# A change to a kernel

A Trainium2 kernel in raw Bass. Each change is traced through the code before it is run; then its result is given, and at the end why.

## The inputs

From the reference program:

~~~python
kernel_name = 'mk_decoder_postln_d2_seqx_r8_f2d658'
~~~

The reference program's inputs, by name, type and shape:

~~~text
x: float32 [4, 256, 256]
ctx_512: float32 [4, 256, 64]
L0_attn_slope_rate: float32 [16, 1, 1]
L0_attn_W_qkvu: float32 [1024, 256]
L0_attn_W_out: float32 [256, 256]
L0_xattn_W_k: float32 [64, 64]
L0_xattn_b_k: float32 [64]
L0_xattn_ln_gamma: float32 [256]
L0_xattn_ln_beta: float32 [256]
L0_ffn_W_router: float32 [256, 8]
L0_ffn_W_gate: float32 [256, 688]
L0_ffn_W_up: float32 [256, 688]
L0_ffn_W_down: float32 [688, 256]
L0_ffn_sA_gate: float32 [256, 8]
L0_ffn_sB_gate: float32 [8, 688]
L0_ffn_sA_up: float32 [256, 8]
L0_ffn_sB_up: float32 [8, 688]
L0_ffn_sA_down: float32 [688, 8]
L0_ffn_sB_down: float32 [8, 256]
L0_ffn_A_gate: float32 [8, 256, 8]
L0_ffn_B_gate: float32 [8, 8, 688]
L0_ffn_A_up: float32 [8, 256, 8]
L0_ffn_B_up: float32 [8, 8, 688]
L0_ffn_A_down: float32 [8, 688, 8]
L0_ffn_B_down: float32 [8, 8, 256]
L0_ffn_expert_bias: float32 [8]
L1_attn_w_norm: float32 [256]
L1_attn_W_in: float32 [256, 1024]
L1_attn_conv_w: float32 [4, 512]
L1_attn_conv_b: float32 [512]
L1_attn_W_xp: float32 [512, 160]
L1_attn_W_dt: float32 [128, 512]
L1_attn_b_dt: float32 [512]
L1_attn_A_log: float32 [512, 16]
L1_attn_D: float32 [512]
L1_attn_W_out: float32 [512, 256]
L1_ffn_router_w: float32 [16, 256]
L1_ffn_w_gate: float32 [16, 256, 176]
L1_ffn_w_up: float32 [16, 256, 176]
L1_ffn_w_down: float32 [16, 176, 256]
L1_ffn_sh_gate: float32 [256, 704]
L1_ffn_sh_up: float32 [256, 704]
L1_ffn_sh_down: float32 [704, 256]
L1_ffn_sh_gate_w: float32 [256, 1]
~~~

## The kernel

This version passes the check below. Parts that the changes do not touch are left out, as marked.

~~~python
from contextlib import ExitStack
import concourse.bass as bass
from concourse import mybir
F32 = mybir.dt.float32
BF16 = mybir.dt.bfloat16
ALU = mybir.AluOpType
ACT = mybir.ActivationFunctionType
AX_X = mybir.AxisListType.X
P = 128
B, S, D = 4, 256, 256
TT, KT = S // P, D // P
H0, HD0 = 16, 16
CD = 64
E0, RANK, DFF = 8, 8, 688
E0S = E0 + 1
LR = E0S * RANK
MT0 = -(-DFF // P)
DI, NS, DTR, NCONV = 512, 16, 128, 4
DT = DI // P
NK = NS // 2
NSTEP = 2 * NK
HQ, HKV, HD1 = 32, 8, 8
HG = HQ // HKV
E1, TOP1, IE, ISH = 16, 4, 176, 704
MTE = E1 * IE // P
MTS = -(-ISH // P)
MT1 = MTE + MTS
MW_RING = 5
NEG = -1e30
HW = 48
C_IDENT, C_DIST, C_CAUSAL, C_HEADMASK, C_PARTID, C_END = 0, 128, 384, 640, 648, 680
V_WN, V_CW, V_CB, V_BDT, V_D, V_ALOG, V_BK, V_BCS, V_END = 0, 2, 18, 22, 26, 30, 94, 95, 96
R_GAMMA, R_BETA, R_BK, R_EB, R_SLOPE, R_END = 0, 256, 512, 576, 584, 600
PAIRS = [f"at{i}" for i in range(H0 // 2)]
FFN_G = [f"fg{m}" for m in range(MT0)]
STEPS = [f"s{n}" for n in range(NSTEP)]
BMAX = [f"bm{i}" for i in range(HQ // 2)]
BG = [f"bg{g}{c}" for g in range(HKV) for c in "ab"]
BE = [f"be{m}" for m in range(MT1)]
FRONT = (["load", "qkv"] + PAIRS + ["oa", "ob", "xa", "xb", "xc", "xd", "fa1", "fa2", "fa3"] + FFN_G +
         ["fd1", "fd2", "fd3", "m1", "m2", "m3", "m4", "m5", "d1", "d2", "d3", "d4"] + STEPS + ["u1", "u2"])
BACK = ["bq1", "bq2", "bq3"] + BMAX + BG + ["ba1", "ba2", "br1", "br2", "br3"] + BE + ["bout"]
AFTER = {"load": 2, "qkv": 1, "at0": 1, "at1": 1, "at2": 2, "at3": 2, "at5": 3, "at6": 2, "at7": 3, "oa": 2, "ob":
         2, "xa": 1, "xb": 2, "xc": 4, "xd": 3, "fa1": 1, "fa2": 1, "fa3": 2, "fg0": 1, "fg1": 1, "fg2": 1, "fg3":
         1, "fg4": 1, "fg5": 2, "fd1": 1, "fd2": 1, "fd3": 1, "m1": 1, "m2": 2, "m5": 2, "d1": 1, "d2": 2, "d3": 2,
         "d4": 1, "s0": 1, "s1": 1, "s2": 1, "s3": 1, "s4": 1, "s5": 1, "s6": 1, "s7": 1, "s8": 1, "s9": 1, "s11":
         2, "s15": 1}
AFTER_PE = {"load": 2, "qkv": 1, "at0": 1, "at1": 2, "at2": 2, "at3": 1, "at5": 3, "at6": 2, "at7": 3, "oa": 2,
            "ob": 2, "xa": 1, "xb": 2, "xc": 4, "xd": 3, "fa1": 2, "fa3": 2, "fg0": 1, "fg1": 1, "fg2": 1, "fg3": 1,
            "fg4": 1, "fg5": 2, "fd1": 1, "fd2": 1, "fd3": 1, "m1": 1, "m2": 2, "m5": 2, "d1": 1, "d2": 2, "d3": 2,
            "d4": 1, "s0": 1, "s1": 1, "s2": 1, "s3": 1, "s4": 1, "s5": 1, "s6": 1, "s7": 1, "s8": 1, "s9": 1,
            "s10": 1, "s11": 1, "s15": 1}
AFTER_DVE = {"load": 2, "qkv": 1, "at0": 1, "at1": 1, "at2": 2, "at3": 2, "at5": 3, "at6": 2, "at7": 3, "oa": 2,
             "ob": 2, "xa": 1, "xb": 2, "xc": 4, "xd": 3, "fa1": 1, "fa2": 1, "fa3": 2, "fg0": 1, "fg1": 1, "fg2":
             1, "fg3": 1, "fg4": 1, "fg5": 2, "fd1": 1, "fd2": 1, "fd3": 1, "m1": 1, "m2": 2, "m5": 2, "d1": 1,
             "d2": 2, "d3": 2, "d4": 1, "s0": 1, "s1": 1, "s2": 1, "s3": 1, "s4": 1, "s5": 1, "s6": 1, "s7": 1,
             "s8": 1, "s9": 1, "s11": 2, "s15": 1}
def merged(after):
    assert sum(after.values()) == len(BACK)
    back, out = iter(BACK), []
    for ph in FRONT:
        out += [("F", ph)] + [("B", next(back)) for _ in range(after.get(ph, 0))]
    return out
class Steps:
    def __init__(self, sem, known, ahead):
        self.sem, self.known, self.ahead = sem, known, ahead
        self.number, self.count, self.seen = {}, 0, 0
        self.total = known["total"] if known else 1
        self.base = self.total * ahead
    def begin(self):
        if self.count:
            assert self.count == self.seen or not self.seen
            self.seen = self.count
        self.count = 0
    def step(self, name=None):
        self.count += 1
        if name is not None:
            self.number[name] = self.count
        return self.sem
    def at(self, name, b):
        number = self.known["number"][name] if self.known else 1
        return self.sem, b * self.total + (number + self.base)
    def last(self, b):
        return self.sem, b * self.total + (self.count + self.base)
    def end(self, b):
        return self.sem, b * self.total + (self.total + self.base)
def build(nc, ins, out, known):
    ctx = ExitStack()
    with ctx:
        def sb(name, shape, dt=F32):
            return ctx.enter_context(nc.sbuf_tensor(name, shape, dt))
        def sem(name):
            return ctx.enter_context(nc.semaphore(name))
        FA = E0 + 2 * LR
        FDN = D + LR
# ... lines 96 to 120 left out
        ident_bf = sb("ident_bf", [P, P], BF16)
# ... lines 122 to 138 left out
        xa = sb("xa", [P, TT, D])
        xb = sb("xb", [P, TT, D])
# ... lines 141 to 162 left out
        A_RING = 6
# ... lines 164 to 179 left out
        CW = S + NCONV - 1
        xc = arena[:, 4608:4608 + DT * CW].rearrange("p (d n) -> p d n", d=DT)
        acc = arena[:, 5664:6688]
        th_c = arena[:, 6688:7712]
# ... lines 184 to 190 left out
        yz = arena[:, 8192:9216].rearrange("p (d n) -> p d n", d=DT)
        dtr, bct, bcr = arena[:, 9216:9472], arena[0:32, 9472:9728], arena[0:32, 9728:9984]
        bcm = arena[0:32, 9984:10112].bitcast(BF16)
        x4 = sb("x4", [P, TT, D])
        x5 = sb("x5", [P, TT, D])
        xq = sb("xq", [P, TT, D])
        c_tok = sb("c_tok", [P, TT, CD])
        kr = sb("kr", [P, TT, CD])
        v32 = sb("v32", [P, TT, HKV, 32])
        big = sb("big", [P, 4096], BF16)
        q_sl = big[:, 0:4096].rearrange("p (t h n) -> p (t h) n", t=TT, h=HQ)
        q_tr = big[:, 0:4096].rearrange("p (t h n) -> p t h n", t=TT, h=HQ // 2)
        k_tok = sb("k_tok", [P, TT, HKV, P], BF16)
        k_sl = k_tok[:, :, :, :].rearrange("p t g (v w) -> p (t g) v w", v=2)
        probs = big[:, :].bitcast(F32).rearrange("p (r n) -> p r n", r=4)
        q_t = sb("q_t", [P, HQ // 2, S], BF16)
        k_t = sb("k_t", [P, HKV, S], BF16)
        ao = q_t[:, :, :].rearrange("p h t -> p (h t)").bitcast(F32).rearrange("p (g t) -> p g t", g=HKV)
        nmx = sb("nmx", [P, TT, 2, HQ // 2])
        nmb = sb("nmb", [P, TT, HQ], BF16)
        nm_t = sb("nm_t", [HQ, S], BF16)
        rec = sb("rec", [P, 4, 16])
        st6b = sb("st6b", [P, TT, 6])
        mvb = sb("mvb", [P, TT, 2])
        veb = sb("veb", [P, TT])
        rsb = sb("rsb", [P, TT])
        smb = sb("smb", [P, 16])
        lg1 = sb("lg1", [P, TT, E1 + 1])
        pr1 = sb("pr1", [P, TT, E1 + 8])
        rp1 = sb("rp1", [P, TT, E1 + 8])
        v81 = sb("v81", [P, TT, 8])
        tr1 = sb("tr1", [P, TT, 8])
        cb = sb("cb", [P, TT, 32])
        cbr = sb("cbr", [P, TT, 32])
        cp = sb("cp", [P, TT, 96], BF16)
        c_t = sb("c_t", [P, S], BF16)
        crs = ao[:, 0:4, :].rearrange("p (r m) n -> p r m n", r=2)
        thg, hraw = ao[:, 4:6, :], ao[:, 6:8, :]
        spare = sb("spare", [P, (KT + 3) * S])
        x5t = spare[:, 0:KT * S].rearrange("p (k t) -> p k t", k=KT)
        hid1 = spare[:, KT * S:(KT + 3) * S].rearrange("p (r t) -> p r t", r=3)
        F = [ctx.enter_context(nc.psum_tensor(f"F{i}", [P, 512], F32)) for i in range(4)]
        K = [ctx.enter_context(nc.psum_tensor(f"B{i}", [P, 512], F32)) for i in range(4)]
        def two(bank):
            return bank[:, :].rearrange("p (t n) -> p t n", t=2)
        def halfword(bank):
            return bank[:, :].bitcast(BF16)
        names = ["pe_front", "act_front", "dve_front", "pool_front", "pe_back", "act_back", "dve_back", "pool_back"]
        steps = {n: Steps(sem(n), known.get(n), n.endswith("back")) for n in names}
        pf, af, df, gf, pb, ab, db, gb = (steps[n] for n in names)
        consts_in = sem("consts_in")
        weights_in = sem("weights_in")
        l0_in, f_in = sem("l0_in"), sem("f_in")
        x_in = sem("x_in")
        c_in = sem("c_in")
        mw_in = [sem(f"mw_in{i}") for i in range(MW_RING)]
        nm_in = sem("nm_in")
        out_done = sem("out_done")
        init = sem("init")
        expand_filled = sem("expand_filled")
        init_v = sem("init_v")
        init_a = sem("init_a")
        N_INIT, N_INIT_V, N_INIT_A = 14, 6, 17
        ORDER, ORDER_PE, ORDER_DVE = merged(AFTER), merged(AFTER_PE), merged(AFTER_DVE)
        block = ctx.enter_context(nc.Block())
        def run(eng, front, back, begin_f, begin_b, order):
            def fresh():
                for n in begin_f + begin_b:
                    n.begin()
            for ph in FRONT:
                front(0, ph)
            with eng.Fori(1, B) as b:
                fresh()
                for stream, ph in order:
                    (front if stream == "F" else back)(b if stream == "F" else b - 1, ph)
            fresh()
            for ph in BACK:
                back(B - 1, ph)
            fresh()
        def head(n):
            q, j = divmod(n, 4)
            return 8 * (q // 2) + 2 * j + q % 2
        def later(b):
            return not (isinstance(b, int) and b == 0)
        @block.sync
        def _(sp):
            sp.dma_start(arena[:, 0:C_END], ins["consts"]).then_inc(consts_in, 16)
            sp.dma_start(rows[:, :], ins["rows"]).then_inc(consts_in, 16)
            sp.dma_start(vec[:, :], ins["vec"]).then_inc(consts_in, 16)
            sp.dma_start(wk[:, :], ins["wk"]).then_inc(consts_in, 16)
            def load(b):
                row = bass.ds(b, 1)
                sp.dma_start(w_l0, ins["w_l0"]).then_inc(l0_in, 16)
                sp.dma_start(x_tok[:, :, :], ins["x_tok"][row].rearrange("o p t n -> p (o t) n")).then_inc(x_in, 16)
                sp.dma_start(x_t[:, :, :], ins["x_t"][row].rearrange("o p t n -> p (o t) n")).then_inc(x_in, 16)
                sp.dma_start(ctx_t[:, :], ins["ctx_t"][row].rearrange("o p n -> (o p) n")).then_inc(x_in, 16)
            def front(b, ph):
                if ph == "ob":
                    sp.wait_ge(*pf.at("wo", b))
                    sp.dma_start(w_f, ins["w_f"]).then_inc(f_in, 16)
                    if later(b):
                        sp.wait_ge(*gf.at("k_split", b - 1))
                    sp.dma_start(c_tok[:, :, :], ins["c_tok"][bass.ds(b, 1)].rearrange("o p t n -> p (o t) n"))\
                        .then_inc(c_in, 16)
                if ph == "m5" and not (isinstance(b, int) and b == B - 1):
                    sp.wait_ge(*pf.at("down", b))
                    sp.wait_ge(*df.at("x_tok_read", b))
                    load(b + 1)
            def back(b, ph):
                if ph == "bq1":
                    sp.wait_ge(*pb.at(f"down{MT1 - 1}", b - 1))
                    for m in range(MW_RING):
                        sp.dma_start(mw[:, m, :], ins["w_moe"][m]).then_inc(mw_in[m], 16)
                if ph == "bg0a":
                    sp.wait_ge(*ab.at("nm_t", b))
                    for v in range(2):
                        sp.dma_start(q_t[64 * v + HW:64 * v + HW + 1, :, :], nm_t[HQ // 2 * v:HQ // 2 * v + HQ // 2, :])\
                            .then_inc(nm_in, 16)
                if ph in BE and BE.index(ph) + MW_RING < MT1:
                    m = BE.index(ph)
                    sp.wait_ge(*pb.at(f"down{m}", b))
                    sp.dma_start(mw[:, m % MW_RING, :], ins["w_moe"][m + MW_RING])\
                        .then_inc(mw_in[m % MW_RING], 16)
                if ph == "bout":
                    sp.wait_ge(*db.at("y", b))
                    sp.dma_start(out[bass.ds(b, 1)].rearrange("o (t p) n -> p (o t) n", p=P), x5[:, :, :])\
                        .then_inc(out_done, 16)
            load(0)
            sp.dma_start(w_lb[:, :], ins["w_lb"]).then_inc(weights_in, 16)
            sp.dma_start(w_m[:, :], ins["w_m"]).then_inc(weights_in, 16)
            sp.dma_start(wr1[:, :, :], ins["wr1"]).then_inc(weights_in, 16)
            for ph in FRONT:
                front(0, ph)
            with sp.Fori(1, B - 1) as b:
                for stream, ph in ORDER:
                    (front if stream == "F" else back)(b if stream == "F" else b - 1, ph)
            for stream, ph in ORDER:
                (front if stream == "F" else back)(B - 1 if stream == "F" else B - 2, ph)
            for ph in BACK:
                back(B - 1, ph)
            sp.wait_ge(out_done, 16 * B)
        @block.gpsimd
        def _(pool):
# ... lines 334 to 350 left out
            for i, s_ in enumerate((pb, gb, db, ab)):
                g.memset(x4[:, 0, i:i + 1], 0.0).then_inc(s_.sem, s_.total)
            def fill_expand():
                g.memset(expand[:, :], 0.5).then_inc(expand_filled, 1)
# ... lines 355 to 367 left out
            def settle():
                g.tensor_tensor(idle_g[:, :], ones[:, :], ones[:, :], ALU.mult).then_inc(gf.step(), 1)
            def rsqrt(dst, src, wait, steps_, name):
                pool.wait_ge(*wait)
                g.tensor_tensor(dst[:, :], src[:, :], minus_half[:, :], ALU.pow).then_inc(steps_.step(name), 1)
# ... lines 373 to 385 left out
            def front(b, ph):
# ... lines 387 to 409 left out
                if ph == "m2":
# ... lines 411 to 413 left out
                    settle()
                    g.memset(q_sl[:, :, HW:], 0.0).then_inc(gf.step("zero_q"), 1)
                    g.tensor_copy(v32[:, :, :, 0:HD1], c_tok[:, :, :].rearrange("p t (g d) -> p t g d", d=HD1))\
                        .then_inc(gf.step("v32"), 1)
# ... lines 418 to 421 left out
                    def slot(j):
                        return k_sl[:, :, :, 8 * j:8 * j + 8]
# ... lines 424 to 455 left out
        def _(act):
# ... lines 457 to 460 left out
            for h in range(H0):
                a.activation(decay[:, h, :], arena[:, C_DIST:C_DIST + S], ACT.Exp,
                             scale=rows[:, R_SLOPE + h:R_SLOPE + h + 1]).then_inc(init_a, 1)
            def copy(dst, src, steps_, name, **kw):
                a.activation(dst, src, ACT.Copy, **kw).then_inc(steps_.step(name), 1)
            def front(b, ph):
# ... lines 467 to 500 left out
                if ph == "xd":
                    act.wait_ge(*df.at("nmx", b))
                    for t in range(TT):
                        a.activation(ee[:, t, :], en[:, t, :], ACT.Exp, bias=small[:, t:t + 1],
# ... lines 505 to 538 left out
                if ph in ("m4", "m5"):
                    i = ("m4", "m5").index(ph)
                    act.wait_ge(*df.at(f"conv{i}", b))
                    half = slice(512 * i, 512 * i + 512)
                    a.activation(th_u[:, half], acc[:, half], ACT.Tanh, scale=0.5).then_inc(af.step(f"th_u{i}"), 1)
                if ph == "m4":
                    for i in range(2):
# ... lines 546 to 551 left out
                if ph == "d2":
# ... lines 553 to 559 left out
                    act.wait_ge(*pf.at("bct", b))
                    copy(bct[:, :], F[2][0:32, 0:S], af, "bct", scale=vec[0:32, V_BCS:V_BCS + 1])
                    act.wait_ge(*af.last(b))
                    a.activation(e1, e1, ACT.Exp, scale=-1.0).then_inc(af.step("e1"), 1)
# ... lines 564 to 568 left out
                if ph == "d4":
# ... lines 570 to 572 left out
                    for bank in F[0:2]:
                        a.activation(two(bank)[:, :, 0:1].rearrange("p t o -> p (t o)"), minus_half[:, :], ACT.Copy,
                                     scale=0.0).then_inc(af.step(), 1)
                    act.wait_ge(*df.at("delta", b))
                    scan_decay(b, 0)
                if ph in STEPS[:-1]:
                    scan_decay(b, STEPS.index(ph) + 1)
            def scan_decay(b, n):
                dp, k = divmod(n, NK)
                for i in range(2):
                    if n >= 1:
                        act.wait_ge(*df.at(f"scan{n - 1}_{i}", b))
                    d = 2 * dp + i
                    for s in range(2):
                        j = d * NS + 2 * k + s
                        ins_ = a.activation(two(F[i])[:, s, 1:S], delta[:, d, 1:S], ACT.Exp, scale=a_neg[:, j:j + 1])
                    ins_.then_inc(af.step(f"dA{n}_{i}"), 1)
            def replicate(b, k):
                act.wait_ge(*pf.at(f"rep{k}", b))
                copy(b_rep[:, k, :], F[(k + 1) % 4][:, :], af, f"rep{k}")
            def back(b, ph):
                if ph == "bq1":
                    act.wait_ge(*pb.at("kt0", b))
                    copy(k_t[:, 0:4, :].rearrange("p g t -> p (g t)"), halfword(K[0]), ab, "kt0")
                if ph == "bq2":
                    act.wait_ge(*gf.at("zero_q", b))
                    act.wait_ge(*df.at("x4", b))
                    xf = x4[:, :, :].rearrange("p t (h d) -> p (t h) d", d=HD1)
                    qf = xq[:, :, :].rearrange("p t (h d) -> p (t h) d", d=HD1)
                    copy(q_sl[:, :, 0:8], xf, ab, "qh")
                    act.wait_ge(*db.at("qr", b))
                    copy(q_sl[:, :, 16:24], qf, ab, "qm")
                    act.wait_ge(*db.at("qr2", b))
                    copy(q_sl[:, :, 40:48], qf, ab, "ql")
                if ph == "bq3":
                    for i in (0, 2):
                        act.wait_ge(*pb.at(f"qt{i}", b))
                        copy(q_t[:, 4 * i:4 * i + 4, :].rearrange("p h t -> p (h t)"), halfword(K[i]), ab, f"qt{i}")
                if ph in BG:
                    gi, half = divmod(BG.index(ph), 2)
                    if gi == 0 and half == 0:
                        act.wait_ge(*pb.at("nm_t", b))
                        copy(nm_t[:, :], halfword(K[2])[0:HQ, 0:S], ab, "nm_t")
                    for j in (2 * half, 2 * half + 1):
                        m = 4 * gi + j
                        act.wait_ge(*pb.at(f"sT{m}", b))
                        if gi >= 1:
                            act.wait_ge(*pb.at(f"av{gi - 1}" if half else f"avh{gi - 1}", b))
                        a.activation(probs[:, m % 4, :], K[m % 2][:, :], ACT.Exp).then_inc(ab.step(f"p{m}"), 1)
                if ph == "br1":
                    act.wait_ge(*pb.at("x5t", b))
                    copy(x5t[:, :, :], two(K[0]), ab, "x5t")
                if ph == "br2":
                    act.wait_ge(*pb.at("lg", b))
                    copy(lg1[:, :, :], two(K[1])[:, :, 0:E1 + 1], ab, "lg1")
                    act.wait_ge(*db.at("nm1", b))
                    for t in range(TT):
                        a.activation(pr1[:, t, 0:E1], lg1[:, t, 0:E1], ACT.Exp, bias=smb[:, t:t + 1],
                                     accum_out=smb[:, 2 + t:3 + t]).then_inc(ab.step(f"pr{t}"), 1)
                    a.activation(smb[:, 4:6], lg1[:, :, E1:E1 + 1].rearrange("p t o -> p (t o)"), ACT.Tanh, scale=0.5)\
                        .then_inc(ab.step("tsg"), 1)
                if ph == "br3":
                    act.wait_ge(*pb.at("c_t", b))
                    copy(c_t[0:96, :], halfword(K[2])[0:96, 0:S], ab, "c_t")
                if ph in BE:
                    m = BE.index(ph)
                    p = m // 2
                    act.wait_ge(*pb.at(f"gu{m}", b))
# ... lines 641 to 644 left out
                    if m % 2 == 0:
                        act.wait_ge(*pb.at(f"cr{p}", b))
                        if p >= 2:
                            act.wait_ge(*gb.at(f"hid{2 * p - 3}", b))
                        copy(crs[:, p % 2, :, :], two(K[2]), ab, f"cr{p}")
            run(act, front, back, [af], [ab], ORDER)
        @block.tensor
        def _(pe):
            t_ = nc.tensor
            def mm(dst, lhsT, rhs, start, stop):
                return t_.matmul(dst, lhsT, rhs, start=start, stop=stop, skip_group_check=True)
            def turn(bank, src, steps_, name):
                for k in range(KT):
                    for t in range(TT):
                        last = t_.transpose(bank[:, k * S + t * P:k * S + t * P + P], src[:, t, k * P:k * P + P],
                                            ident[:, :])
                last.then_inc(steps_.step(name), 1)
            def project(bank, w, cols, src, steps_, name):
                for i, c in enumerate(cols):
                    for k in range(KT):
                        last = mm(bank[:, i * S:i * S + S], w[:, k, c:c + P], src[:, k, :], k == 0, k == KT - 1)
                last.then_inc(steps_.step(name), 1)
            def linear_av(b, q):
                f, par = q // 2, q % 2
                for s in range(TT):
                    for j in range(4):
                        r = (4 * q + j) % A_RING
                        w = att[:, r, 0:S] if s == 0 else att[:, r, S:S + P]
                        last = t_.matmul(F[3][32 * j:32 * j + 32, f * S + s * P:f * S + S],
                                         vz[:, s, 8 * f + 2 * j + par, :], w,
                                         start=(par == 0 and s == 0), stop=(par == 1 and s == 1),
                                         skip_group_check=True)
                last.then_inc(pf.step(f"av{q}"), 1)
            def spread(bank, j, name):
                for s in range(2):
                    last = mm(bank[:, s * S:s * S + S], pick[:, j + s:j + s + 1].to_broadcast([P, P]), bcp[:, :],
                              True, True)
                last.then_inc(pf.step(name), 1)
            def replicate(b, k):
                if k == 0:
                    pe.wait_ge(*df.at("bcp", b))
                    pe.wait_ge(*af.at("bct", b))
                if k >= 4:
                    pe.wait_ge(*af.at(f"rep{k - 4}", b))
                spread(F[(k + 1) % 4], 2 * k, f"rep{k}")
            def spread_c(b, n):
                if n == 0:
                    pe.wait_ge(*af.at("rep5", b))
                else:
                    pe.wait_ge(*df.at(f"hc{n - 1}", b))
                spread(F[2], NS + 2 * (n % NK), f"c{n}")
            def gate_up(m):
                for u, w in enumerate((wgate, wup)):
                    for k in range(KT):
                        mm(F[3 * (m % 2)][:, u * S:u * S + S], w[:, k, m * P:m * P + P], xt[:, k, :],
                           k == 0 and u == 0, False)
            def down0(m):
                for t in range(TT):
                    last = mm(F[1 + t][:, 0:FDN], hid0[:, m, t * P:t * P + P], wdown[:, m, :],
                              m == 0, m == MT0 - 1)
                return last
            def sum_states(b, n):
                dp, k = divmod(n, NK)
                if n == 0:
                    pe.wait_ge(*af.at(f"rep{NK - 1}", b))
                if n == NK:
                    pe.wait_ge(*df.at("y_read0", b))
                pe.wait_ge(*df.at(f"hc{n}", b))
                for i in range(2):
                    for s in range(2):
                        last = mm(F[3][:, i * S:i * S + S], ident[:, :], hb[:, n % 4, i, s * S:s * S + S],
                                  k == 0 and i == 0 and s == 0, k == NK - 1 and s == 1)
                last.then_inc(pf.step(f"y{n}"), 1)
            def scan_out(b, i):
                pe.wait_ge(*df.at(f"yz{i}", b))
                for d in (2 * i, 2 * i + 1):
                    for t in range(TT):
                        last = mm(F[0][:, t * D:t * D + D], yz[:, d, t * P:t * P + P], wmo[:, d, :],
                                  d == 0 and t == 0, d == DT - 1)
                return last
            def front(b, ph):
# ... lines 726 to 765 left out
                if ph == "oa":
# ... lines 767 to 774 left out
                    last.then_inc(pf.step("kv_tok"), 1)
                    mm(F[1][0:CD, 0:S], wk[:, :], ctx_t[:, :], True, True).then_inc(pf.step("kv_t"), 1)
                if ph == "ob":
                    pe.wait_ge(*df.at("kv", b))
# ... lines 779 to 884 left out
                if ph in STEPS:
                    n = STEPS.index(ph)
                    spread_c(b, n)
                    if n >= 1:
# ... lines 889 to 897 left out
            def attend(b, g, t):
                if t == 0 and g >= 2:
                    pe.wait_ge(*db.at(f"ao{g - 2}", b))
                for j in range(4):
                    i, v = divmod(j, 2)
                    m = 4 * g + 2 * t + v
                    pe.wait_ge(*ab.at(f"p{m}", b))
                    last = t_.matmul(K[2 + g % 2][32 * j:32 * j + 32, 0:S], v32[:, t, g, :],
                                     probs[:, m % 4, i * S:i * S + S], start=(t == 0), stop=(t == TT - 1),
                                     skip_group_check=True)
                last.then_inc(pb.step(f"av{g}" if t == TT - 1 else f"avh{g}"), 1)
            def expert_down(b, m):
                pe.wait_ge(*gb.at(f"hid{m}", b))
                for t in range(TT):
                    last = mm(K[3][:, t * D:t * D + D], hid1[:, m % 3, t * P:t * P + P],
                              mw[:, m % MW_RING, 2 * D:3 * D],
                              m == 0 and t == 0, m == MT1 - 1)
                last.then_inc(pb.step(f"down{m}"), 1)
            def back(b, ph):
                if ph in ("bq1", "bq3"):
                    if ph == "bq1":
                        pe.wait_ge(*db.end(b - 1))
                        pe.wait_ge(*gf.at("k_split", b))
                    else:
                        pe.wait_ge(*db.at("qsl", b))
                        pe.wait_ge(*ab.at("ql", b))
                    name, src, banks = ("kt", k_tok, 2) if ph == "bq1" else ("qt", q_tr, 4)
                    for i in range(banks):
                        hw = halfword(K[i])
                        for h in range(4):
                            for t in range(TT):
                                last = t_.transpose(hw[:, h * S + t * P:h * S + t * P + P],
                                                    src[:, t, 4 * i + h, :], ident_bf[:, :])
                        last.then_inc(pb.step(f"{name}{i}"), 1)
                if ph in BMAX:
                    n = BMAX.index(ph)
                    g, s = divmod(n, 2)
                    if n == 0:
                        pe.wait_ge(*ab.at("qt2", b))
                        pe.wait_ge(*db.at("qt3", b))
                    if n >= 2:
                        pe.wait_ge(*db.at(f"mx{n - 2}", b))
                    for i in range(2):
                        for v in range(2):
                            r = slice(64 * v, 64 * v + HW)
                            last = mm(K[2 * (n % 2) + v][:, i * S:i * S + S], q_t[r, 2 * g + i, s * P:s * P + P],
                                      k_t[r, g, :], True, True)
                    last.then_inc(pb.step(f"ms{n}"), 1)
                if ph in BG:
                    g, t = divmod(BG.index(ph), 2)
                    if g == 0 and t == 0:
                        pe.wait_ge(*db.at("nmb", b))
                        hw = halfword(K[2])
                        for i in range(TT):
                            last = t_.transpose(hw[0:32, i * P:i * P + P], nmb[:, i, :], ident_bf[:, :])
                        last.then_inc(pb.step("nm_t"), 1)
                        pe.wait_ge(nm_in, b * 32 + 32)
                    for v in range(2):
                        m = 4 * g + 2 * t + v
                        r = slice(64 * v, 64 * v + HW + 1)
                        if m >= 2:
                            pe.wait_ge(*ab.at(f"p{m - 2}", b))
                        mm(K[m % 2][:, :], k_t[r, g, t * P:t * P + P],
                           q_t[r, 2 * g:2 * g + 2, :].rearrange("p h t -> p (h t)"), True, True)\
                            .then_inc(pb.step(f"sT{m}"), 1)
                    if t == 1:
                        attend(b, g, 0)
                    elif g >= 1:
                        attend(b, g - 1, 1)
                if ph == "ba1":
                    attend(b, HKV - 1, 1)
                if ph == "ba2":
                    for i in range(4):
                        s, half = divmod(i, 2)
                        if i == 0:
                            pe.wait_ge(*db.at("ao7", b))
                        for g in range(4):
                            last = t_.transpose(K[i][:, g * P:g * P + P], ao[:, 4 * half + g, s * P:s * P + P],
                                                ident[:, :])
                        last.then_inc(pb.step(f"ot{i}"), 1)
                if ph == "br1":
                    pe.wait_ge(*db.at("x5", b))
                    turn(K[0], x5, pb, "x5t")
                if ph == "br2":
                    pe.wait_ge(*ab.at("x5t", b))
                    for t in range(TT):
                        for k in range(KT):
                            last = mm(two(K[1])[:, t, 0:E1 + 1], x5t[:, k, t * P:t * P + P], wr1[:, k, :],
                                      k == 0, k == KT - 1)
                    last.then_inc(pb.step("lg"), 1)
                if ph == "br3":
                    pe.wait_ge(*db.at("cp", b))
                    hw = halfword(K[2])
                    for t in range(TT):
                        last = t_.transpose(hw[0:96, t * P:t * P + P], cp[:, t, :], ident_bf[:, :])
                    last.then_inc(pb.step("c_t"), 1)
                if ph in BE:
                    m = BE.index(ph)
                    p, slot = m // 2, m % MW_RING
                    pe.wait_ge(mw_in[slot], b * (len(range(slot, MT1, MW_RING)) * 16) + (m // MW_RING) * 16 + 16)
                    if m >= 2:
                        pe.wait_ge(*db.at(f"gu{m - 2}", b))
# ... lines 1000 to 1018 left out
        def _(dve):
            v = nc.vector
            dve.wait_ge(consts_in, 64)
            v.tensor_copy(ident[:, :], arena[:, C_IDENT:C_IDENT + P]).then_inc(init_v, 1)
            v.tensor_copy(ident_bf[:, :], arena[:, C_IDENT:C_IDENT + P]).then_inc(init_v, 1)
            v.tensor_scalar(headmask[:, :], arena[:, C_HEADMASK:C_HEADMASK + 8], 0.25, None, ALU.mult)\
                .then_inc(init_v, 1)
# ... lines 1026 to 1034 left out
            def own(steps_, b):
                dve.wait_ge(*steps_.last(b))
            def settle():
                v.memset(idle_v[:, :], 0.0)
# ... lines 1039 to 1053 left out
            def ln_front(b, dst, name, mark):
                layernorm(b, xp, dst, df, gf, name, st6, mv, ve, rs)
                df.number[mark] = df.count
            def top(bi, v8, tr, rp, k, width, steps_, b):
                settle()
                for t in range(TT):
                    v.max(v8[:, t, :], bi[:, t, 0:width]).then_inc(steps_.step(), 1)
                own(steps_, b)
                v.tensor_copy(tr[:, :, 0:k], v8[:, :, 0:k]).then_inc(steps_.step(), 1)
                own(steps_, b)
                settle()
                for t in range(TT):
                    v.match_replace(rp[:, t, :], tr[:, t, :], bi[:, t, :], 2 * NEG).then_inc(steps_.step(), 1)
                own(steps_, b)
            def front(b, ph):
# ... lines 1069 to 1109 left out
                if ph == "xc":
                    dve.wait_ge(*pf.at("sim", b))
                    for t in range(TT):
                        v.bn_stats(st6[:, t, :], two(F[1])[:, t, :]).then_inc(df.step(), 1)
                    own(df, b)
                    settle()
# ... lines 1116 to 1130 left out
                    own(df, b)
                    v.tensor_reduce(small[:, 0:2], en, AX_X, ALU.max, negate=True).then_inc(df.step("nmx"), 1)
                if ph == "xd":
                    dve.wait_ge(*af.at("ex1", b))
# ... lines 1135 to 1140 left out
                if ph == "fa2":
# ... lines 1142 to 1151 left out
                    own(df, b)
                    v.tensor_reduce(small[:, 0:2], sc0[:, :, :], AX_X, ALU.add).then_inc(df.step(), 1)
                    own(df, b)
                    v.tensor_scalar(small[:, 2:4], small[:, 0:2], 1e-8, None, ALU.add).then_inc(df.step(), 1)
# ... lines 1156 to 1183 left out
                if ph == "fd3":
                    dve.wait_ge(*pf.at("down2", b))
                    for t in range(TT):
                        v.tensor_tensor(xp[:, t, :], F[1 + t][:, 0:D], xb[:, t, :], ALU.add).then_inc(df.step(), 1)
                    ln_front(b, xa, "ln3", "x3")
                if ph == "m1":
                    v.memset(xc[:, :, 0:NCONV - 1], 0.0).then_inc(df.step(), 1)
                    dve.wait_ge(*af.at("sq1", b))
                    v.tensor_scalar(ve[:, :], small[:, 4:6], 1.0 / D, 1e-5, ALU.mult, ALU.add)\
# ... lines 1193 to 1197 left out
                if ph == "m4":
                    for i in range(2):
                        dve.wait_ge(*af.at(f"xc{i}", b))
                        for k in range(NCONV):
                            if k:
# ... lines 1203 to 1264 left out
                if ph == "u2":
                    xpf, xaf = (x[:, :, :].rearrange("p t n -> p (t n)") for x in (xp, xa))
                    v.tensor_scalar(xpf, xaf, 2.0, None, ALU.mult).then_inc(df.step(), 1)
                    own(df, b)
# ... lines 1269 to 1271 left out
            def conv_silu(b, i):
                dve.wait_ge(*af.at(f"th_u{i}", b))
                half = slice(512 * i, 512 * i + 512)
                v.scalar_tensor_tensor(u2[:, 2 * i:2 * i + 2, :].rearrange("p d t -> p (d t)"), th_u[:, half], 1.0,
                                       acc[:, half], ALU.add, ALU.mult).then_inc(df.step(f"u2_{i}"), 1)
            def gated_output(b, i):
                dve.wait_ge(*pf.at(f"y{NK * i + NK - 1}", b))
                for d in (2 * i, 2 * i + 1):
                    v.scalar_tensor_tensor(yz[:, d, :], u2[:, d, :], d_half[:, d:d + 1],
                                           two(F[3])[:, d % 2, :], ALU.mult, ALU.add)\
                        .then_inc(df.step(f"y_read{i}"), 1)
                own(df, b)
                y_ = yz[:, 2 * i:2 * i + 2, :]
                v.tensor_tensor(y_, y_, sres[:, 2 * i:2 * i + 2, :], ALU.mult).then_inc(df.step(f"yz{i}"), 1)
            def back(b, ph):
                x4f, xqf, x5f = (x[:, :, :].rearrange("p t n -> p (t n)") for x in (x4, xq, x5))
                if ph == "bq1":
                    dve.wait_ge(*pb.at("kt1", b))
                    v.tensor_copy(k_t[:, 4:8, :].rearrange("p g t -> p (g t)"), halfword(K[1]))\
                        .then_inc(db.step("kt1"), 1)
                if ph == "bq3":
                    for i in (1, 3):
                        dve.wait_ge(*pb.at(f"qt{i}", b))
                        v.tensor_copy(q_t[:, 4 * i:4 * i + 4, :].rearrange("p h t -> p (h t)"), halfword(K[i]))\
                            .then_inc(db.step(f"qt{i}"), 1)
                if ph == "bq2":
                    qr = xq[:, :, :].rearrange("p t (h d) -> p (t h) d", d=HD1)
                    xf = x4[:, :, :].rearrange("p t (h d) -> p (t h) d", d=HD1)
                    dve.wait_ge(*ab.at("qh", b))
                    v.tensor_tensor(qr, xf, q_sl[:, :, 0:8], ALU.subtract).then_inc(db.step("qr"), 1)
                    v.tensor_copy(q_sl[:, :, 8:16], q_sl[:, :, 0:8]).then_inc(db.step(), 1)
                    v.tensor_copy(q_sl[:, :, 32:40], q_sl[:, :, 0:8]).then_inc(db.step(), 1)
                    dve.wait_ge(*ab.at("qm", b))
                    v.tensor_tensor(qr, qr, q_sl[:, :, 16:24], ALU.subtract).then_inc(db.step("qr2"), 1)
                    v.tensor_copy(q_sl[:, :, 24:32], q_sl[:, :, 16:24]).then_inc(db.step("qsl"), 1)
                if ph in BMAX:
                    n = BMAX.index(ph)
                    g, s = divmod(n, 2)
                    dve.wait_ge(*pb.at(f"ms{n}", b))
                    for i in range(2):
                        v.tensor_reduce(nmx[:, s, i, 2 * g:2 * g + 2], two(K[2 * (n % 2) + i]), AX_X, ALU.max,
                                        negate=True).then_inc(db.step(f"mx{n}"), 1)
                    if ph == BMAX[-1]:
                        own(db, b)
                        v.tensor_copy(nmb[:, :, :], nmx[:, :, :, :].rearrange("p t v h -> p t (v h)"))\
                            .then_inc(db.step("nmb"), 1)
                if ph in BG or ph == "ba1":
                    g = BG.index(ph) // 2 - 1 if ph in BG else HKV - 1
                    if g >= 0 and (ph == "ba1" or ph.endswith("a")):
                        dve.wait_ge(*pb.at(f"av{g}", b))
                        v.tensor_copy(ao[:, g, :], K[2 + g % 2][:, 0:S]).then_inc(db.step(f"ao{g}"), 1)
                if ph == "ba2":
                    for i in range(4):
                        s, half = divmod(i, 2)
                        dve.wait_ge(*pb.at(f"ot{i}", b))
                        o = K[i][:, :].rearrange("p (h c) -> p h c", c=32)
                        v.reciprocal(rec[:, i, :], o[:, :, HD1:HD1 + 1].rearrange("p h o -> p (h o)"))\
                            .then_inc(db.step(), 1)
                        own(db, b)
                        v.tensor_tensor(xq[:, s, half * P:half * P + P].rearrange("p (h d) -> p h d", d=HD1),
                                        o[:, :, 0:HD1], rec[:, i, :].unsqueeze(2).to_broadcast([P, 16, HD1]),
                                        ALU.mult).then_inc(db.step(), 1)
                    own(db, b)
                    v.tensor_tensor(xqf, xqf, x4f, ALU.add).then_inc(db.step("x4_read"), 1)
# ... lines 1336 to 1338 left out
                    db.number["x5"] = db.count
                if ph == "br2":
                    dve.wait_ge(*ab.at("lg1", b))
                    v.tensor_reduce(smb[:, 0:2], lg1[:, :, 0:E1], AX_X, ALU.max, negate=True)\
                        .then_inc(db.step("nm1"), 1)
                    dve.wait_ge(*ab.at("tsg", b))
                    v.reciprocal(smb[:, 6:8], smb[:, 2:4]).then_inc(db.step(), 1)
# ... lines 1346 to 1355 left out
                    own(db, b)
                    v.tensor_reduce(smb[:, 8:10], cb[:, :, 0:E1], AX_X, ALU.add).then_inc(db.step(), 1)
                    own(db, b)
                    v.tensor_scalar(smb[:, 10:12], smb[:, 8:10], 1e-9, None, ALU.max).then_inc(db.step(), 1)
                    own(db, b)
                    v.reciprocal(smb[:, 12:14], smb[:, 10:12]).then_inc(db.step(), 1)
# ... lines 1362 to 1391 left out
def kernel(**inputs):
# ... lines 1393 to 1397 left out
    def tiles(w, rows_=None):
        k, n = w.shape
        t = -(-k // P)
        full = np.zeros((t * P, n), f)
        full[:k] = w
        return full.reshape(t, P, n).transpose(1, 0, 2)
    def wide(w, n):
        full = np.zeros((w.shape[0], n), f)
        full[:, :w.shape[1]] = w
        return full
    def flat(*parts):
        return np.ascontiguousarray(np.concatenate([p.reshape(p.shape[0], -1) for p in parts], axis=1))
    def lora_a(experts, shared):
        return np.concatenate([experts.transpose(1, 0, 2).reshape(shared.shape[0], -1), shared], axis=1)
    def lora_b(experts, shared):
        return np.concatenate([experts.reshape(-1, shared.shape[1]), shared], axis=0)
# ... lines 1414 to 1416 left out
        np.eye(P, dtype=f), np.maximum(m - p, 0).astype(f), (m >= p).astype(f),
        (p // HD0 == np.arange(8)[None, :]).astype(f), (p % 32 == np.arange(32)[None, :]).astype(f)], axis=1)
    bcs = np.where(p < NS, 0.25, 0.5).astype(f)
    def column(v):
        return v.reshape(-1, P).T
# ... lines 1422 to 1445 left out
    def units(experts, shared):
        w = np.zeros((D, MT1 * P), f)
        w[:, :E1 * IE] = experts.transpose(1, 0, 2).reshape(D, -1)
        w[:, E1 * IE:E1 * IE + ISH] = shared
        return w.reshape(KT, P, MT1, P).transpose(2, 1, 0, 3).reshape(MT1, P, -1)
# ... lines 1451 to 1461 left out
    def program(known):
        nc = bacc.Bacc("TRN2", target_bir_lowering=False, num_devices=1)
        ins = {k: nc.dram_tensor("in_" + k, v.shape, mybir.dt.from_np(v.dtype), kind="ExternalInput").ap()
               for k, v in arrays.items()}
        out = nc.dram_tensor("y", (B, S, D), F32, kind="ExternalOutput").ap()
        return nc, build(nc, ins, out, known)
# ... lines 1468 to 1472 left out
~~~

## The check

Each version is built for the chip and then run in the instruction-level simulator with its race detector on. The run must end, and the outputs must be finite and agree with the reference within bounds. A version can fail by a data race, a semaphore race, a deadlock, NaN or inf, wrong values, a read of memory that it has not written, or a refusal by the build. The simulator fills memory that was never written with NaN and refuses most reads of bytes that still belong to an earlier tile. The race detector takes semaphore waits and drains, with what follows from them, as order. Queue order serves between TensorE's matmuls and transposes, except in the row-tile case below; on another engine it does not order a compute instruction's write after an earlier compute instruction's read, whatever the distance. It also counts as data races, when nothing orders them, two engines on one PSUM bank and 32-partition quadrant, reads included; two matmuls from different row tiles of one tiling mode into one bank and quadrant; and two Pool instructions in which different Q7 cores both read or both write the same 16 partitions, the cores being counted from each operand's start partition. A wait on an engine's compute instruction covers its earlier compute instructions. Most reads of SBUF or PSUM bytes last written under another tensor's name are refused, padding included.

## Change 1, to the kernel above

~~~diff
--- before.py
+++ after.py
@@ -39,19 +39,19 @@
 BE = [f"be{m}" for m in range(MT1)]
 FRONT = (["load", "qkv"] + PAIRS + ["oa", "ob", "xa", "xb", "xc", "xd", "fa1", "fa2", "fa3"] + FFN_G +
          ["fd1", "fd2", "fd3", "m1", "m2", "m3", "m4", "m5", "d1", "d2", "d3", "d4"] + STEPS + ["u1", "u2"])
-BACK = ["bq1", "bq2", "bq3"] + BMAX + BG + ["ba1", "ba2", "br1", "br2", "br3"] + BE + ["bout"]
-AFTER = {"load": 2, "qkv": 1, "at0": 1, "at1": 1, "at2": 2, "at3": 2, "at5": 3, "at6": 2, "at7": 3, "oa": 2, "ob":
-         2, "xa": 1, "xb": 2, "xc": 4, "xd": 3, "fa1": 1, "fa2": 1, "fa3": 2, "fg0": 1, "fg1": 1, "fg2": 1, "fg3":
+BACK = ["bq1", "bq2", "bq3"] + BMAX[:9] + ["bn0"] + BMAX[9:] + BG[:1] + ["bn1"] + BG[1:] + ["ba1", "ba2", "br1", "br2", "br3"] + BE + ["bout"]
+AFTER = {"load": 2, "qkv": 1, "at0": 1, "at1": 1, "at2": 2, "at3": 2, "at5": 4, "at6": 2, "at7": 3, "oa": 2, "ob":
+         3, "xa": 1, "xb": 2, "xc": 4, "xd": 3, "fa1": 1, "fa2": 1, "fa3": 2, "fg0": 1, "fg1": 1, "fg2": 1, "fg3":
          1, "fg4": 1, "fg5": 2, "fd1": 1, "fd2": 1, "fd3": 1, "m1": 1, "m2": 2, "m5": 2, "d1": 1, "d2": 2, "d3": 2,
          "d4": 1, "s0": 1, "s1": 1, "s2": 1, "s3": 1, "s4": 1, "s5": 1, "s6": 1, "s7": 1, "s8": 1, "s9": 1, "s11":
          2, "s15": 1}
-AFTER_PE = {"load": 2, "qkv": 1, "at0": 1, "at1": 2, "at2": 2, "at3": 1, "at5": 3, "at6": 2, "at7": 3, "oa": 2,
-            "ob": 2, "xa": 1, "xb": 2, "xc": 4, "xd": 3, "fa1": 2, "fa3": 2, "fg0": 1, "fg1": 1, "fg2": 1, "fg3": 1,
+AFTER_PE = {"load": 2, "qkv": 1, "at0": 1, "at1": 2, "at2": 2, "at3": 1, "at5": 4, "at6": 2, "at7": 3, "oa": 2,
+            "ob": 3, "xa": 1, "xb": 2, "xc": 4, "xd": 3, "fa1": 2, "fa3": 2, "fg0": 1, "fg1": 1, "fg2": 1, "fg3": 1,
             "fg4": 1, "fg5": 2, "fd1": 1, "fd2": 1, "fd3": 1, "m1": 1, "m2": 2, "m5": 2, "d1": 1, "d2": 2, "d3": 2,
             "d4": 1, "s0": 1, "s1": 1, "s2": 1, "s3": 1, "s4": 1, "s5": 1, "s6": 1, "s7": 1, "s8": 1, "s9": 1,
             "s10": 1, "s11": 1, "s15": 1}
-AFTER_DVE = {"load": 2, "qkv": 1, "at0": 1, "at1": 1, "at2": 2, "at3": 2, "at5": 3, "at6": 2, "at7": 3, "oa": 2,
-             "ob": 2, "xa": 1, "xb": 2, "xc": 4, "xd": 3, "fa1": 1, "fa2": 1, "fa3": 2, "fg0": 1, "fg1": 1, "fg2":
+AFTER_DVE = {"load": 2, "qkv": 1, "at0": 1, "at1": 1, "at2": 2, "at3": 2, "at5": 4, "at6": 2, "at7": 3, "oa": 2,
+             "ob": 3, "xa": 1, "xb": 2, "xc": 4, "xd": 3, "fa1": 1, "fa2": 1, "fa3": 2, "fg0": 1, "fg1": 1, "fg2":
              1, "fg3": 1, "fg4": 1, "fg5": 2, "fd1": 1, "fd2": 1, "fd3": 1, "m1": 1, "m2": 2, "m5": 2, "d1": 1,
              "d2": 2, "d3": 2, "d4": 1, "s0": 1, "s1": 1, "s2": 1, "s3": 1, "s4": 1, "s5": 1, "s6": 1, "s7": 1,
              "s8": 1, "s9": 1, "s11": 2, "s15": 1}
@@ -206,9 +206,9 @@
         q_t = sb("q_t", [P, HQ // 2, S], BF16)
         k_t = sb("k_t", [P, HKV, S], BF16)
         ao = q_t[:, :, :].rearrange("p h t -> p (h t)").bitcast(F32).rearrange("p (g t) -> p g t", g=HKV)
-        nmx = sb("nmx", [P, TT, 2, HQ // 2])
-        nmb = sb("nmb", [P, TT, HQ], BF16)
-        nm_t = sb("nm_t", [HQ, S], BF16)
+        nmx = sb("nmx", [P, TT, 2, 2, HQ // 4])
+        nmb = sb("nmb", [P, TT, 2, HQ // 2], BF16)
+        nm_t = sb("nm_t", [HQ // 2, 2, S], BF16)
         rec = sb("rec", [P, 4, 16])
         st6b = sb("st6b", [P, TT, 6])
         mvb = sb("mvb", [P, TT, 2])
@@ -244,7 +244,7 @@
         x_in = sem("x_in")
         c_in = sem("c_in")
         mw_in = [sem(f"mw_in{i}") for i in range(MW_RING)]
-        nm_in = sem("nm_in")
+        nm_in = [sem(f"nm_in{i}") for i in range(2)]
         out_done = sem("out_done")
         init = sem("init")
         expand_filled = sem("expand_filled")
@@ -301,11 +301,6 @@
                     sp.wait_ge(*pb.at(f"down{MT1 - 1}", b - 1))
                     for m in range(MW_RING):
                         sp.dma_start(mw[:, m, :], ins["w_moe"][m]).then_inc(mw_in[m], 16)
-                if ph == "bg0a":
-                    sp.wait_ge(*ab.at("nm_t", b))
-                    for v in range(2):
-                        sp.dma_start(q_t[64 * v + HW:64 * v + HW + 1, :, :], nm_t[HQ // 2 * v:HQ // 2 * v + HQ // 2, :])\
-                            .then_inc(nm_in, 16)
                 if ph in BE and BE.index(ph) + MW_RING < MT1:
                     m = BE.index(ph)
                     sp.wait_ge(*pb.at(f"down{m}", b))
@@ -608,11 +603,16 @@
                     for i in (0, 2):
                         act.wait_ge(*pb.at(f"qt{i}", b))
                         copy(q_t[:, 4 * i:4 * i + 4, :].rearrange("p h t -> p (h t)"), halfword(K[i]), ab, f"qt{i}")
+                if ph in ("bn0", "bn1"):
+                    i = ("bn0", "bn1").index(ph)
+                    act.wait_ge(*pb.at(f"nm{i}", b))
+                    copy(nm_t[:, i, :], halfword(K[2])[0:HQ // 2, 0:S], ab, f"nm{i}")
+                    act.wait_ge(*ab.last(b))
+                    for v in range(2):
+                        r = 64 * v + HW
+                        act.dma_start(q_t[r:r + 1, 8 * i:8 * i + 8, :], nm_t[8 * v:8 * v + 8, i, :]).then_inc(nm_in[i], 16)
                 if ph in BG:
                     gi, half = divmod(BG.index(ph), 2)
-                    if gi == 0 and half == 0:
-                        act.wait_ge(*pb.at("nm_t", b))
-                        copy(nm_t[:, :], halfword(K[2])[0:HQ, 0:S], ab, "nm_t")
                     for j in (2 * half, 2 * half + 1):
                         m = 4 * gi + j
                         act.wait_ge(*pb.at(f"sT{m}", b))
@@ -929,9 +929,17 @@
                                 last = t_.transpose(hw[:, h * S + t * P:h * S + t * P + P],
                                                     src[:, t, 4 * i + h, :], ident_bf[:, :])
                         last.then_inc(pb.step(f"{name}{i}"), 1)
+                if ph in ("bn0", "bn1"):
+                    i = ("bn0", "bn1").index(ph)
+                    pe.wait_ge(*db.at(f"nmb{i}", b))
+                    for t in range(TT):
+                        last = t_.transpose(halfword(K[2])[0:HQ // 2, t * P:t * P + P], nmb[:, t, i, :], ident_bf[:, :])
+                    last.then_inc(pb.step(f"nm{i}"), 1)
                 if ph in BMAX:
                     n = BMAX.index(ph)
                     g, s = divmod(n, 2)
+                    if n == 9:
+                        pe.wait_ge(*ab.at("nm0", b))
                     if n == 0:
                         pe.wait_ge(*ab.at("qt2", b))
                         pe.wait_ge(*db.at("qt3", b))
@@ -945,13 +953,12 @@
                     last.then_inc(pb.step(f"ms{n}"), 1)
                 if ph in BG:
                     g, t = divmod(BG.index(ph), 2)
-                    if g == 0 and t == 0:
-                        pe.wait_ge(*db.at("nmb", b))
-                        hw = halfword(K[2])
-                        for i in range(TT):
-                            last = t_.transpose(hw[0:32, i * P:i * P + P], nmb[:, i, :], ident_bf[:, :])
-                        last.then_inc(pb.step("nm_t"), 1)
-                        pe.wait_ge(nm_in, b * 32 + 32)
+                    if t == 0 and g == 0:
+                        pe.wait_ge(*db.at(f"mx{len(BMAX) - 2}", b))
+                    if t == 1 and g == 0:
+                        pe.wait_ge(*ab.at("nm1", b))
+                    if t == 0 and g % 4 == 0:
+                        pe.wait_ge(nm_in[g // 4], b * 32 + 32)
                     for v in range(2):
                         m = 4 * g + 2 * t + v
                         r = slice(64 * v, 64 * v + HW + 1)
@@ -1309,12 +1316,12 @@
                     g, s = divmod(n, 2)
                     dve.wait_ge(*pb.at(f"ms{n}", b))
                     for i in range(2):
-                        v.tensor_reduce(nmx[:, s, i, 2 * g:2 * g + 2], two(K[2 * (n % 2) + i]), AX_X, ALU.max,
-                                        negate=True).then_inc(db.step(f"mx{n}"), 1)
-                    if ph == BMAX[-1]:
+                        v.tensor_reduce(nmx[:, s, g // 4, i, 2 * (g % 4):2 * (g % 4) + 2], two(K[2 * (n % 2) + i]),
+                                        AX_X, ALU.max, negate=True).then_inc(db.step(f"mx{n}"), 1)
+                    if n % 8 == 7:
                         own(db, b)
-                        v.tensor_copy(nmb[:, :, :], nmx[:, :, :, :].rearrange("p t v h -> p t (v h)"))\
-                            .then_inc(db.step("nmb"), 1)
+                        v.tensor_copy(nmb[:, :, n // 8, :], nmx[:, :, n // 8, :, :].rearrange("p t v h -> p t (v h)"))\
+                            .then_inc(db.step(f"nmb{n // 8}"), 1)
                 if ph in BG or ph == "ba1":
                     g = BG.index(ph) // 2 - 1 if ph in BG else HKV - 1
                     if g >= 0 and (ph == "ba1" or ph.endswith("a")):
~~~

### Trace

1. The hunks in order.
 - `BACK` gains `bn0` after `bm8` and `bn1` after `bg0a`. `AFTER`, `AFTER_PE` and `AFTER_DVE` raise `at5` to 4 and `ob` to 3.
 - `nmx` becomes [P,2,2,2,8], `nmb` [P,2,2,16] and `nm_t` [16,2,256].
 - `nm_in` becomes two semaphores.
 - SP loses its wait on `nm_t` and the two row DMAs.
 - ACT gains `bn0`/`bn1`: copy K[2] to `nm_t[:, i]`, wait, then two DMAs into `q_t` rows 48 and 112. The old `nm_t` copy goes.
 - PE gains `bn0`/`bn1` transposes into K[2] and a wait at n == 9. The BG waits change to `mx14`, `nm1` and `nm_in[g // 4]`.
 - DVE writes `nmx` by halves and `nmb0`/`nmb1` at n = 7 and 15.

2. Phase counts. MT1 = 22 + 6 = 28, so the old `BACK` had 3+16+16+5+28+1 = 69 entries; the new one has 71. Each table gains 2, so the assertion in `merged` holds. Placement in `AFTER`: load takes bq1, bq2; qkv bq3; at0 bm0; at1 bm1; at2 bm2, bm3; at3 bm4, bm5; at5 bm6, bm7, bm8, bn0; at6 bm9, bm10; at7 bm11 to bm13; oa bm14, bm15; ob bg0a, bn1, bg0b. In `AFTER_PE`, at1 takes bm1, bm2, at2 bm3, bm4, at3 bm5, and at5 again ends at bn0. Both added phases fall in the same front slot on every engine.

3. Do the head indices survive? DVE writes `nmx[:, s, g // 4, i, 2 * (g % 4):...+2]`, where `i` selects bank K[2*(n%2)+i], which is row group v. For g=5, v=1 that is half 1, v 1, entries 2 and 3. `rearrange("p t v h -> p t (v h)")` merges strides 8 and 1 into 16, so the entries sit at columns 10 and 11. The transpose puts them on rows 10 and 11 of K[2], and the copy puts them in `nm_t[10:12, 1, :]`. The DMA with v=1 takes `nm_t[8:16, 1, :]` to `q_t[112, 8:16, :]`, so the entries land on heads 10 and 11, which equal 2g and 2g+1. g=0, v=0 lands at `q_t[48, 0:2]`. The token index is `t * P`, matching `nmb[:, t, i, :]` and s. Values match the old layout.

4. Is each half complete when copied? n=7 is g=3, s=1, so n=0..7 cover g=0..3 for both s. `own(db, b)` waits for the last reduce first. n=15 does the same for g=4..7. The reduce output is [P,2] from [P,2,256], and one PSUM input on VectorE is allowed.

5. Bank K[2] around `bn0`. ms7 wrote K[2], K[3]; mx7 reads them; `nmb0` comes after mx7. PE waits on `nmb0`, then transposes, so DVE has left the bank. ms8 uses K[0], K[1] after waiting for mx6, and mx8 reads only those. ACT reads K[2] after `nm0`. ms9 would overwrite K[2], but `if n == 9: pe.wait_ge(*ab.at("nm0", b))` comes before its matmuls, and the mx7 wait covers DVE. Nothing is open there, row tiles included, since the ms7 matmuls ended before mx7.

6. Bank use around `bg0a`. sT0 goes to K[0] and sT1 to K[1], last written by ms14 and read by mx14. The new wait is `mx{len(BMAX) - 2}` = mx14, whose recorded number is the second of its two increments, so both banks are free. DVE may still be reading K[2], K[3] for mx15, which are other banks. `bn1` waits on `nmb1`, after mx15, then writes K[2]. Could `attend(b, 0, 0)` in bg0b hit K[2] while ACT copies it? `if t == 1 and g == 0` waits for ab `nm1` before anything of bg0b. K[3] is first written by attend(b, 1, 0), long after mx15.

7. Transpose form. Input [128,16] bf16, identity bf16, output `halfword(K[2])[0:16, ...]` bf16 of even unit-step length, starting on a 4-byte boundary. The Trainium skill's PSUM page says a 2-byte transpose writes each element at its own address in that case. ACT reads only the 16 partitions and 256 columns just written. Later users of K[2] start with `start=True`, so cleared bits do no harm.

8. DMA source. The ACT copy is followed by `act.wait_ge(*ab.last(b))` before `act.dma_start`, so completion, not queue order, protects `nm_t`. Slots i=0 and i=1 are different bytes, so the nm1 copy may run beside the nm0 DMA. For item b+1, the copy waits on pb `nm0`, and PE has by then passed `nm_in[0]` for item b. The overwrite is ordered. ACT is an HWDGE issuer and the transfer neither casts nor accumulates. 8 × 256 elements stand on each side, in the shape style of the old 16 × 256 transfer.

9. DMA destination. Writes go to partitions 48 and 112, heads 8i..8i+7. Earlier writes: ACT's qt0 and qt2 copies, covered by `ab.last`; DVE's qt1 and qt3, covered by PE's wait on `qt3` at n=0 and then ACT's wait on pb `nm0`. Does a max matmul read those rows while they are written? `r = slice(64 * v, 64 * v + HW)` stops at 47 and 111, and ms8 onward uses heads 8 and up while nm0 writes heads 0..7. The bytes are disjoint on both counts. `nm1` follows ms15.

10. Readers of the bias row. sT uses `64 * v + HW + 1` rows, including 48 and 112. g=0 waits `nm_in[0]` and g=4 waits `nm_in[1]`; g 1..3 and 5..7 follow in PE order. g=3 touches heads 6 and 7, the last of half 0; g=4 starts at 8. All covered.

11. The alias `ao`. `ao[:, g]` is `q_t` heads 2g, 2g+1. ao0 is written after av0, which follows `nm_in[0]`; ao4 is written after av4, which follows `nm_in[1]`. With nm1 still in flight during g=0..3, ao0..ao3 touch heads 0..7 and the DMA touches 8..15. No overlap.

12. Semaphore values. Each `nm_in[i]` gets 32 per item and the wait is b*32+32: 32, 64, 96, 128. It needs both DMAs in full. The next item's pair is issued only after pb `nm0`/`nm1` of that item, which follow PE's waits of the previous one, so no later increment can fill an earlier wait. pb, ab and db totals each rise by 1, and `known` recomputes them.

13. Reuse by VectorE. mx0 of item b+1 overwrites `nmx` half 0, which the nmb0 copy read. DVE waits on ms0 of b+1, and PE issued it after waiting on `nmb1` of item b, so the read is ordered. `nmb` slot 0 is rewritten after ms7 of b+1, later than PE's transposes of item b.

14. Can the new waits close a cycle? PE bn0 needs DVE bm7, which needs ms7, already issued. PE bm9 needs ACT bn0, which needs only PE bn0. PE bg0a needs the nm0 DMAs, issued in at5. PE bg0b needs ACT bn1; ACT bg0a before it needs sT0 and sT1, issued by PE bg0a. ACT's own wait is on work already issued. The engines' front phases are partly left out, but the two added phases sit in the same slots throughout, and every wait that the change adds points to the same or an earlier back phase.

15. The removed SP wait on `nm_t`. Later SP actions carry their own waits: `down`, `x_tok_read`, `wo`, `k_split`, `y`. None of the printed transfers leans on it. Left-out lines in `back` or `front` could name `nmb` or `nm_t`; none printed does.

16. Space. `nm_t` grows from 512 to 1024 bytes per partition; the others keep their size. The total cannot be formed from the printed allocations, and the growth is small.

17. Weighing. No fault was found in values, banks, semaphores or order. The riskiest new access is the nm0 transposes into K[2] between ms7 and ms9, closed by PE's waits on `nmb0` and then on ab `nm0` at n == 9. Next is the early sT0 into K[0], closed by `mx14` and `nm_in[0]`. The residual risk is the left-out lines and the 512 added bytes. The version is expected to pass.

Verdict before the run: it passes the check (chance of passing: 88 in 100).

### Result

The version passed the check. It also gave the right result on a Trainium2 chip.

## Why change 1 passed

A near version failed with a data race:

~~~text
PsumBankConflict: PSUM bank conflict (core 0): PE WRITE(B2) and the earlier Activation READ(B2) both use PSUM bank 6, partitions 0-31, and nothing orders them: the earlier instruction is Activation instruction #169 and engine PE is only synchronized with Activation instructions through #168.
Prior Instruction I-1439 : ACT Activation wait:S[pe_back]>=R[Activation_tmp_1436] out=[dt.bfloat16@nm_t_set+256:[[512, 16], [1, 256]]] in=[dt.bfloat16@B2_set:[[1024, 16], [1, 256]], 0, 1, 0] func=ActivationFunctionType.Copy  update:S[act_back]++1
[cut]
~~~

From that version to this one:

~~~diff
--- before.py
+++ after.py
@@ -956,4 +956,6 @@
                     if t == 0 and g == 0:
                         pe.wait_ge(*db.at(f"mx{len(BMAX) - 2}", b))
+                    if t == 1 and g == 0:
+                        pe.wait_ge(*ab.at("nm1", b))
                     if t == 0 and g % 4 == 0:
                         pe.wait_ge(nm_in[g // 4], b * 32 + 32)
~~~

The easiest place to break is `bn1`. PE transposes the second half of the maxima into K[2], ACT copies it out as `nm1`, and `attend(b, 0, 0)` in `bg0b` then writes `K[2 + g % 2]`, again K[2]. PE's other waits there are `p0` and `p1`, for `sT2`, `sT3` and the attend matmuls. ACT issues both in `bg0a`, before the `nm1` copy, so they do not cover it. `if t == 1 and g == 0: pe.wait_ge(*ab.at("nm1", b))` does.

The near version lacks exactly that wait. Its message names a PE write of B2 against the ACT Copy reading B2 into `nm_t_set+256`, the second half, with PE synchronized only through #168 while the copy is #169. That fits `p1` followed by `nm1`. The rule, in the message and on the PSUM skill page, is that two engines on one bank and 32-partition quadrant need an order, even when one only reads.

The first half has its own guard: `ms9` reuses K[2] only after `ab.at("nm0", b)`. The early `sT0` and `sT1` wait for `mx14` and the DMA count on `nm_in[0]`; the second DMA pair is awaited at g = 4, before the `sT` matmuls read the bias rows of heads 8 to 15.

The trace in hindsight. The forecast was right. Step 6 decided it: it asked whether `attend(b, 0, 0)` could meet ACT's copy in K[2] and closed it with the `nm1` wait, the one wait the near version lacks. Step 17 ranked the `nm0` transposes as the riskiest access; the run that failed was at `nm1`. The pass settles the doubts of steps 15 and 16 about left-out users of `nm_t` or `nmb` and about space. Step 14 relied partly on left-out front phases, and the pass settles that too.

To carry over. When a phase that borrows a PSUM bank is moved between two others, find the next writer of that bank and check that its wait covers the borrower's read itself, for example by naming that read or a later compute instruction of the same engine, and not only an earlier instruction of the same engine.
